# A change to a kernel

A Trainium2 kernel in Tile for eight cores. Each change is traced through the code before it is run; then its result is given, and at the end why.

## The inputs

From the reference program:

~~~python
kernel_name = 'mk_prb_d1_jaxref_r8_4e994b'
_drawn_inputs = setup_float32
def setup_float32(seed: int=0):
    np.random.seed(seed)
    _w = jnp.asarray
    def _L0_attn_setup():
        import jax, jax.numpy as jnp
        import numpy as np
        DIM = 128
        HEADS = 16
        HEAD_DIM = DIM // HEADS
        def get_rope_matrix(seq_len: int, dim: int) -> jnp.ndarray:
            half = dim // 2
            inv_freq = 1.0 / 10000.0 ** (jnp.arange(half, dtype=jnp.float32) / half)
            sinusoid = jnp.arange(seq_len, dtype=jnp.float32)[:, None] * inv_freq[None, :]
            return jnp.concatenate([jnp.cos(sinusoid), jnp.sin(sinusoid)], axis=-1)
        key = jax.random.key(0)
        ks = jax.random.split(key, 6)
        B, T, D = (2, 256, DIM)
        scale = 1.0 / np.sqrt(D)
        return {'x': jax.random.normal(ks[0], (B, T, D), dtype=jnp.float32), 'Wq': jax.random.normal(ks[1], (D, D), dtype=jnp.float32) * scale, 'Wk': jax.random.normal(ks[2], (D, D), dtype=jnp.float32) * scale, 'Wv': jax.random.normal(ks[3], (D, D), dtype=jnp.float32) * scale, 'Wo': jax.random.normal(ks[4], (D, D), dtype=jnp.float32) * scale, 'bo': jax.random.normal(ks[5], (D,), dtype=jnp.float32) * 0.01}
    _L0_attn_in = _L0_attn_setup()
    def _L0_ffn_setup():
        import jax, jax.numpy as jnp
        import numpy as np
        NUM_GEMMS = 8
        HIDDEN = 128
        INTER = 512
        key = jax.random.key(0)
        k_x, k_w1, k_b1, k_w2, k_b2 = jax.random.split(key, 5)
        x = jax.random.normal(k_x, (8, 256, HIDDEN), dtype=jnp.float32)
        s1 = 1.0 / np.sqrt(HIDDEN)
        s2 = 1.0 / np.sqrt(INTER)
        W1 = jax.random.uniform(k_w1, (NUM_GEMMS, INTER, HIDDEN), jnp.float32, -s1, s1)
        b1 = jax.random.uniform(k_b1, (NUM_GEMMS, INTER), jnp.float32, -s1, s1)
        W2 = jax.random.uniform(k_w2, (NUM_GEMMS, HIDDEN, INTER), jnp.float32, -s2, s2)
        b2 = jax.random.uniform(k_b2, (NUM_GEMMS, HIDDEN), jnp.float32, -s2, s2)
        return {'x': x, 'W1': W1, 'b1': b1, 'W2': W2, 'b2': b2}
    _L0_ffn_in = _L0_ffn_setup()
    _d = {'L0_attn_x': _L0_attn_in['x'], 'L0_attn_Wq': _L0_attn_in['Wq'], 'L0_attn_Wk': _L0_attn_in['Wk'], 'L0_attn_Wv': _L0_attn_in['Wv'], 'L0_attn_Wo': _L0_attn_in['Wo'], 'L0_attn_bo': _L0_attn_in['bo'], 'L0_ffn_W1': _L0_ffn_in['W1'], 'L0_ffn_b1': _L0_ffn_in['b1'], 'L0_ffn_W2': _L0_ffn_in['W2'], 'L0_ffn_b2': _L0_ffn_in['b2']}
    _x0 = _d['L0_attn_x']
    _d['L0_attn_x'] = jax.random.normal(jax.random.fold_in(jax.random.key(0), 1), (8, 512, 128), dtype=_x0.dtype)
    del _x0
    return _d
def setup_float32(seed=0):
    import zlib
    import numpy as np
    out = dict(_drawn_inputs(seed))
    spreads = {}
    factors = {'L0_attn_bo': 64.0,
     'L0_ffn_W1': 5.414,
     'L0_ffn_b1': 8.0,
     'L0_ffn_W2': 5.129,
     'L0_ffn_b2': 64.0}
    for name, (base, spread) in spreads.items():
        noise = np.random.default_rng([zlib.crc32(name.encode()), seed]).standard_normal(out[name].shape)
        drawn = base * np.exp(spread * noise) if base else spread * noise
        out[name] = jnp.asarray(drawn.astype(out[name].dtype))
    for name, factor in factors.items():
        out[name] = (out[name] * factor).astype(out[name].dtype)
    return out
def setup_inputs():
    return {k: jnp.asarray(v).astype(jnp.bfloat16) for k, v in setup_float32(0).items()}
~~~

## The kernel

This version passes the check below.

~~~python
import numpy as np
import concourse.bass as bass
import concourse.tile as tile
from concourse import mybir
from concourse.libnrt import ArmIdentity
from concourse.kernels.custom_comms.operand import get_peer_info
ALL = ("core_a", "core_b", "hbm")
T, D, H, HD, C = 512, 128, 16, 8, 4
EPS = 1e-5
BLOCKS = ((0, 256), (256, 128), (384, 128))
GROUP = list(range(8))
def input_shard_spec():
    return {
        "L0_attn_x": (ALL, None, None),
        "L0_ffn_W1": (ALL, None, None),
        "L0_ffn_b1": (ALL, None),
        "L0_ffn_W2": (ALL, None, None),
        "L0_ffn_b2": (ALL, None),
    }
def _rope_gram():
    import ml_dtypes
    half = HD // 2
    inv = (1.0 / 10000.0 ** (np.arange(half, dtype=np.float32) / half)).astype(np.float32)
    ang = np.arange(T, dtype=np.float32)[:, None] * inv[None, :]
    r = np.concatenate([np.cos(ang), np.sin(ang)], axis=-1).astype(np.float64)
    g = np.kron(np.eye(H), r.T @ r)
    hi = g.astype(ml_dtypes.bfloat16)
    lo = (g - hi.astype(np.float64)).astype(ml_dtypes.bfloat16)
    return np.concatenate([hi, lo], axis=1)
def _ident():
    import ml_dtypes
    return np.eye(128).astype(ml_dtypes.bfloat16)
def _send_to_rank0(tc, cc, sem, every, y):
    pa_of = {ArmIdentity(k, n=128).logical: ArmIdentity(k, n=128).pa for k in range(128)}
    for arm in tc.SwitchCoreId([mybir.EngineType.Pool], n=128):
        rank = arm.logical % 8
        root = arm.logical - rank
        if rank:
            to = get_peer_info(arm.pa, pa_of[root])
            cc.remote_dma(
                every[:, rank - 1], y, remote_sem=sem, pid=to.peer_pid, routing_id=to.peer_routing_id,
                dma_engine_mask=to.peer_dma_mask,
            )
        else:
            cc.wait_entry_barrier(synchronizes=[every[:]])
            inc = sum(bin(get_peer_info(pa_of[root + r], arm.pa).peer_dma_mask).count("1") for r in range(1, 8))
            cc.wait_inc(sem, inc, acquire=[every[:]])
def kernel(tc, ins, outs):
    nc = tc.nc
    bf, f32 = mybir.dt.bfloat16, mybir.dt.float32
    ACT = mybir.ActivationFunctionType
    ALU = mybir.AluOpType
    ET = mybir.EngineType
    x = ins["L0_attn_x"][0, :, :].rearrange("(p c) d -> p c d", c=C)
    out = outs[0]
    gram = nc.inline_tensor(_rope_gram(), name="rope_gram")
    eye = nc.inline_tensor(_ident(), name="eye")
    scale = 1.0 / float(np.sqrt(np.float32(HD)))
    with tc.sbuf_pool(name="sb", bufs=1) as sb, tc.psum_pool(name="ps", bufs=3) as ps, tc.psum_pool(
        name="b0", bufs=1
    ) as pb0, tc.psum_pool(name="b1", bufs=1) as pb1:
        every = [sb.tile([128, 7, n // 128 * D], bf, name=f"every{i}") for i, (_, n) in enumerate(BLOCKS)]
        for e in every:
            nc.gpsimd.memset(e[:], 0.0)
        x_sb = sb.tile([128, C, D], bf, name="x_sb")
        ident = sb.tile([128, 128], bf, name="ident")
        wqkv = sb.tile([128, 3, D], bf, name="wqkv")
        gr = sb.tile([128, 2, D], bf, name="gr")
        wo = sb.tile([128, D], bf, name="wo")
        w1 = sb.tile([128, 4, D], bf, name="w1")
        w2 = sb.tile([128, 512], bf, name="w2")
        b1 = sb.tile([128, 4], bf, name="b1")
        brow = sb.tile([1, 2, D], bf, name="brow")
        nc.sync.dma_start(out=x_sb[:, 0:2], in_=x[:, 0:2])
        nc.scalar.dma_start(out=ident[:], in_=eye[:, :])
        nc.sync.dma_start(out=x_sb[:, 2:4], in_=x[:, 2:4])
        nc.scalar.dma_start(out=wqkv[:, 0, :], in_=ins["L0_attn_Wk"][:, :])
        nc.sync.dma_start(out=wqkv[:, 1, :], in_=ins["L0_attn_Wq"][:, :])
        nc.scalar.preload_act_table_set("natural_log_exp_and_others")
        nc.sync.dma_start(out=wqkv[:, 2, :], in_=ins["L0_attn_Wv"][:, :])
        nc.sync.dma_start(out=w2[:], in_=ins["L0_ffn_W2"][0, :, :])
        nc.sync.dma_start(out=w1[:], in_=ins["L0_ffn_W1"][0, :, :].rearrange("(c p) h -> p c h", p=128))
        nc.sync.dma_start(out=gr[:], in_=gram[:, :].rearrange("p (t d) -> p t d", t=2))
        nc.sync.dma_start(out=wo[:], in_=ins["L0_attn_Wo"][:, :])
        with nc.allow_non_contiguous_dma(reason="512 bias values, once"):
            nc.gpsimd.dma_start(out=b1[:], in_=ins["L0_ffn_b1"][0, :].rearrange("(c p) -> p c", p=128))
        nc.gpsimd.dma_start(out=brow[:, 0, :], in_=ins["L0_ffn_b2"][:, :])
        nc.gpsimd.dma_start(out=brow[:, 1, :], in_=ins["L0_attn_bo"][:].rearrange("(o d) -> o d", o=1))
        vpad = sb.tile([128, C, 4, 4, 4, HD], bf, name="vpad")
        onesp = sb.tile([128, 4, 4, HD], bf, name="onesp")
        onesrow = sb.tile([1, 128], bf, name="onesrow")
        epst = sb.tile([128, 1], f32, name="epst")
        mask = sb.tile([128, 4], f32, name="mask")
        xn = sb.tile([128, C, D], bf, name="xn")
        st = sb.tile([128, C, 6], f32, name="st")
        mv = sb.tile([128, C, 2], f32, name="mv")
        lnv = sb.tile([128, C], f32, name="lnv")
        rstd = sb.tile([128, C], f32, name="rstd")
        xnT = sb.tile([128, T], bf, name="xnT")
        kT = sb.tile([128, T], bf, name="kT")
        qm = sb.tile([128, 4, T], bf, name="qm")
        wo2 = sb.tile([128, D], bf, name="wo2")
        wf = sb.tile([128, D], bf, name="wf")
        bias = sb.tile([1, D], bf, name="bias")
        w2T = sb.tile([128, 4, D], bf, name="w2T")
        base = sb.tile([128, C, D], f32, name="base")
        with tc.collective(
            replica_groups=[GROUP], shared_outs=[e[:] for e in every], sems=len(BLOCKS)
        ) as cc, tc.manual_schedule(engines={ET.PE, ET.Activation, ET.DVE}):
            nc.vector.memset(epst[:], EPS)
            nc.vector.memset(onesrow[:], 1.0)
            nc.vector.memset(onesp[:], 0.0)
            for s in range(4):
                nc.vector.memset(onesp[:, s, s, :], 1.0)
            nc.vector.memset(vpad[:], 0.0)
            def stats(hf):
                for c in (2 * hf, 2 * hf + 1):
                    nc.vector.bn_stats(out=st[:, c, :], in_=x_sb[:, c, :])
                for c in (2 * hf, 2 * hf + 1):
                    nc.vector.bn_aggr(out=mv[:, c, :], in_=st[:, c, :])
                cs = slice(2 * hf, 2 * hf + 2)
                nc.scalar.activation(lnv[:, cs], mv[:, cs, 1], ACT.Ln, bias=epst[:])
                nc.scalar.activation(rstd[:, cs], lnv[:, cs], ACT.Exp, scale=-0.5)
            def norm(hf):
                for c in (2 * hf, 2 * hf + 1):
                    nc.vector.tensor_scalar(
                        out=xn[:, c, :], in0=x_sb[:, c, :], scalar1=mv[:, c, 0:1], scalar2=rstd[:, c : c + 1],
                        op0=ALU.subtract, op1=ALU.mult,
                    )
            def transp(hf):
                xnT_ps = pb1.tile([128, 256], bf, tag="b1", name="xnT_ps")
                for i in range(2):
                    nc.tensor.transpose(xnT_ps[:, i * 128 : (i + 1) * 128], xn[:, 2 * hf + i, :], ident[:])
                return xnT_ps
            def hs(hf):
                return slice(hf * 256, hf * 256 + 256)
            def projqk(pool, tag, hf):
                qk = pool.tile([128, 2, 256], f32, tag=tag, name="qk_ps")
                for i in range(2):
                    nc.tensor.matmul(qk[:, i, :], wqkv[:, i, :], xnT[:, hs(hf)], start=True, stop=True)
                return qk
            def mask_q(qk, hf, s):
                nc.vector.tensor_scalar(
                    out=qm[:, s, hs(hf)], in0=qk[:, 1, :], scalar1=mask[:, s : s + 1], scalar2=None, op0=ALU.mult
                )
            def projv(hf):
                v_ps = pb1.tile([128, 2, 4, 4, HD], f32, tag="b1", name="v_ps")
                for i in range(2):
                    c = 2 * hf + i
                    nc.tensor.matmul(
                        v_ps[:, i].rearrange("p j s d -> p (j s d)"), xnT[:, c * 128 : (c + 1) * 128],
                        wqkv[:, 2, :], start=True, stop=True,
                    )
                return v_ps
            def put_v(v_ps, hf):
                for s in range(4):
                    nc.vector.tensor_copy(vpad[:, 2 * hf : 2 * hf + 2, :, s, s, :], v_ps[:, :, :, s, :])
            stats(0)
            nc.vector.tensor_reduce(
                out=mask[:], in_=ident[:].rearrange("p (j s d) -> p s j d", j=4, s=4),
                axis=mybir.AxisListType.XY, op=ALU.add,
            )
            norm(0)
            xa = transp(0)
            nc.scalar.copy(xnT[:, 0:256], xa[:])
            qk0 = projqk(pb0, "b0", 0)
            nc.scalar.copy(kT[:, 0:256], qk0[:, 0, :])
            mask_q(qk0, 0, 0)
            v0 = projv(0)
            def step_masks0():
                for s in range(1, 4):
                    mask_q(qk0, 0, s)
                put_v(v0, 0)
            def step_stats1():
                stats(1)
                norm(1)
            def step_x1():
                xb = transp(1)
                nc.vector.tensor_copy(xnT[:, 256:512], xb[:])
            def step_qk1():
                qk1 = projqk(pb1, "b1", 1)
                nc.vector.tensor_copy(kT[:, 256:512], qk1[:, 0, :])
                for s in range(4):
                    mask_q(qk1, 1, s)
            def step_v1():
                put_v(projv(1), 1)
            def step_w2():
                w2T_ps = pb1.tile([128, 4, D], bf, tag="b1", name="w2T_ps")
                for c in range(4):
                    nc.tensor.transpose(w2T_ps[:, c, :], w2[:, c * 128 : (c + 1) * 128], ident[:])
                nc.vector.tensor_copy(w2T[:], w2T_ps[:])
            def step_fold():
                fold = pb1.tile([128, 3, D], f32, tag="b1", name="fold")
                nc.tensor.matmul(fold[:, 0, :], gr[:, 0, :], wo[:], start=True, stop=False)
                nc.tensor.matmul(fold[:, 0, :], gr[:, 1, :], wo[:], start=False, stop=True)
                for c in range(4):
                    nc.tensor.matmul(fold[:, 1, :], w1[:, c, :], w2T[:, c, :], start=(c == 0), stop=(c == 3))
                for c in range(4):
                    nc.tensor.matmul(fold[0:1, 2, :], b1[:, c : c + 1], w2T[:, c, :], start=(c == 0), stop=False)
                for i in range(2):
                    nc.tensor.matmul(fold[0:1, 2, :], onesrow[:, 0:1], brow[:, i, :], start=False, stop=(i == 1))
                nc.vector.tensor_copy(wo2[:], fold[:, 0, :])
                nc.vector.tensor_copy(wf[:], fold[:, 1, :])
                nc.vector.tensor_copy(bias[:], fold[0:1, 2, :])
            def step_ffn():
                f_ps = pb1.tile([128, C, D], f32, tag="b1", name="f_ps")
                for c in range(C):
                    nc.tensor.matmul(f_ps[:, c, :], xnT[:, c * 128 : (c + 1) * 128], wf[:], start=True, stop=False)
                    nc.tensor.matmul(f_ps[:, c, :], onesrow[:], bias[:], start=False, stop=True)
                nc.vector.tensor_tensor(out=base[:], in0=f_ps[:], in1=x_sb[:], op=ALU.add)
            groups = []
            for b, (n0, n) in enumerate(BLOCKS):
                cw = 2 * 256 // n // 1
                for c0 in range(0, C, cw):
                    for s in range(4):
                        groups.append((b, s, list(range(c0, c0 + cw)), c0 == 0 and s == 0, c0 + cw == C and s == 3))
            accs = {}
            def scores(g):
                b, s, cs, _, _ = g
                n0, n = BLOCKS[b]
                tiles = []
                for jp in range(2):
                    tiles.append(ps.tile([128, 2, len(cs), n], f32, tag="s", name="sps"))
                for jp in range(2):
                    for i, c in enumerate(cs):
                        for jj in range(2):
                            j = 2 * jp + jj
                            nc.tensor.matmul(
                                tiles[jp][:, jj, i, :],
                                kT[32 * j : 32 * j + 32, c * 128 : (c + 1) * 128],
                                qm[32 * j : 32 * j + 32, s, n0 : n0 + n],
                                start=True, stop=True, tile_position=(32 * j, 0),
                            )
                pts = []
                for jp in range(2):
                    pt = sb.tile([128, 2, len(cs), n], bf, tag="pt", bufs=6, name="pt")
                    nc.scalar.activation(pt[:], tiles[jp][:], ACT.Exp, scale=scale)
                    pts.append(pt)
                return pts
            def pv(g, pts):
                b, s, cs, first, last = g
                n = BLOCKS[b][1]
                if b not in accs:
                    pool, tag = (pb0, "b0") if b % 2 == 0 else (pb1, "b1")
                    accs[b] = pool.tile([128, 2, n], f32, tag=tag, name="acc")
                acc = accs[b]
                for i, c in enumerate(cs):
                    for kind in range(2):
                        for j in range(4):
                            lhsT = vpad[:, c, j, s] if kind == 0 else onesp[:, s]
                            nc.tensor.matmul(
                                acc[32 * j : 32 * j + 32, kind, :],
                                lhsT.rearrange("p q d -> p (q d)"),
                                pts[j // 2][:, j % 2, i, :],
                                start=first and i == 0 and kind == 0,
                                stop=last and i == len(cs) - 1,
                                skip_group_check=True,
                                tile_position=(0, 32 * j),
                            )
            def epilogue(b):
                n0, n = BLOCKS[b]
                k = n // 128
                acc = accs[b]
                rt = sb.tile([128, n], f32, tag=f"rt{b}", name="rt")
                onT = sb.tile([128, n], bf, tag=f"onT{b}", name="onT")
                if b == len(BLOCKS) - 1:
                    lt = sb.tile([128, n], f32, tag="lt", name="lt")
                    nc.scalar.activation(lt[:], acc[:, 1, :], ACT.Ln)
                    nc.scalar.activation(rt[:], lt[:], ACT.Exp, scale=-1.0)
                else:
                    nc.vector.reciprocal(rt[:], acc[:, 1, :])
                nc.vector.tensor_tensor(out=onT[:], in0=acc[:, 0, :], in1=rt[:], op=ALU.mult)
                yp = acc[:, 1, :].rearrange("p (c d) -> p c d", c=k)
                y = sb.tile([128, k, D], bf, tag=f"y{b}", name="y")
                def rest():
                    for c in range(k):
                        nc.tensor.matmul(
                            yp[:, c, :], onT[:, c * 128 : (c + 1) * 128], wo2[:], start=True, stop=True,
                            skip_group_check=True,
                        )
                    c0 = n0 // 128
                    nc.vector.tensor_tensor(out=y[:], in0=yp, in1=base[:, c0 : c0 + k, :], op=ALU.add)
                    yf = y[:].rearrange("p c d -> p (c d)")
                    _send_to_rank0(tc, cc, cc.sems[b], every[b], yf)
                    dst = out[:, :, :].rearrange("r (p c) d -> p r (c d)", c=C)[:, :, n0 // 128 * D : (n0 // 128 + k) * D]
                    nc.scalar.dma_start(out=dst[:, 0, :], in_=yf)
                    nc.sync.dma_start(out=dst[:, 1:8, :], in_=every[b][:])
                return rest
            steps = {
                0: [step_masks0],
                1: [step_stats1, step_x1],
                2: [step_qk1],
                3: [step_v1],
                4: [step_w2],
                5: [step_fold],
                6: [step_ffn],
            }
            prev = None
            later = {}
            for gi, g in enumerate(groups):
                pts = scores(g)
                for f in later.pop(gi, []):
                    f()
                for f in steps.get(gi, []):
                    f()
                if prev is not None:
                    pv(*prev)
                    if prev[0][4]:
                        rest = epilogue(prev[0][0])
                        later.setdefault(gi + 2, []).append(rest)
                prev = (g, pts)
            pv(*prev)
            epilogue(prev[0][0])()
~~~

## The check

Each version is built for the chip and then run in the instruction-level simulator with its race detector on. The run must end, and the outputs must be finite and agree with the reference within bounds. A version can fail by a data race, a semaphore race, a deadlock, NaN or inf, wrong values, a read of memory that it has not written, or a refusal by the build. The simulator fills memory that was never written with NaN and refuses most reads of bytes that still belong to an earlier tile. Tile gives a tile its slot at its first write; tiles of one tag take their slots in the order in which the code first writes them, while other ready work may be reordered; a deadlock over slots is found when the kernel is built.

## Change 1, to the kernel above

~~~diff
--- before.py
+++ after.py
@@ -7,8 +7,9 @@
 ALL = ("core_a", "core_b", "hbm")
 T, D, H, HD, C = 512, 128, 16, 8, 4
 EPS = 1e-5
-BLOCKS = ((0, 256), (256, 128), (384, 128))
+BLOCKS = ((0, 0, 128), (2, 0, 64), (2, 64, 128))
 GROUP = list(range(8))
+SAFE = 35.0
 def input_shard_spec():
     return {
         "L0_attn_x": (ALL, None, None),
@@ -27,9 +28,6 @@
     hi = g.astype(ml_dtypes.bfloat16)
     lo = (g - hi.astype(np.float64)).astype(ml_dtypes.bfloat16)
     return np.concatenate([hi, lo], axis=1)
-def _ident():
-    import ml_dtypes
-    return np.eye(128).astype(ml_dtypes.bfloat16)
 def _send_to_rank0(tc, cc, sem, every, y):
     pa_of = {ArmIdentity(k, n=128).logical: ArmIdentity(k, n=128).pa for k in range(128)}
     for arm in tc.SwitchCoreId([mybir.EngineType.Pool], n=128):
@@ -42,153 +40,211 @@
                 dma_engine_mask=to.peer_dma_mask,
             )
         else:
-            cc.wait_entry_barrier(synchronizes=[every[:]])
+            cc.wait_entry_barrier(synchronizes=[every])
             inc = sum(bin(get_peer_info(pa_of[root + r], arm.pa).peer_dma_mask).count("1") for r in range(1, 8))
-            cc.wait_inc(sem, inc, acquire=[every[:]])
+            cc.wait_inc(sem, inc, acquire=[every])
 def kernel(tc, ins, outs):
     nc = tc.nc
     bf, f32 = mybir.dt.bfloat16, mybir.dt.float32
     ACT = mybir.ActivationFunctionType
     ALU = mybir.AluOpType
     ET = mybir.EngineType
+    AX = mybir.AxisListType
+    V = nc.vector
     x = ins["L0_attn_x"][0, :, :].rearrange("(p c) d -> p c d", c=C)
     out = outs[0]
     gram = nc.inline_tensor(_rope_gram(), name="rope_gram")
-    eye = nc.inline_tensor(_ident(), name="eye")
     scale = 1.0 / float(np.sqrt(np.float32(HD)))
     with tc.sbuf_pool(name="sb", bufs=1) as sb, tc.psum_pool(name="ps", bufs=3) as ps, tc.psum_pool(
         name="b0", bufs=1
     ) as pb0, tc.psum_pool(name="b1", bufs=1) as pb1:
-        every = [sb.tile([128, 7, n // 128 * D], bf, name=f"every{i}") for i, (_, n) in enumerate(BLOCKS)]
-        for e in every:
-            nc.gpsimd.memset(e[:], 0.0)
-        x_sb = sb.tile([128, C, D], bf, name="x_sb")
-        ident = sb.tile([128, 128], bf, name="ident")
-        wqkv = sb.tile([128, 3, D], bf, name="wqkv")
-        gr = sb.tile([128, 2, D], bf, name="gr")
-        wo = sb.tile([128, D], bf, name="wo")
-        w1 = sb.tile([128, 4, D], bf, name="w1")
-        w2 = sb.tile([128, 512], bf, name="w2")
-        b1 = sb.tile([128, 4], bf, name="b1")
-        brow = sb.tile([1, 2, D], bf, name="brow")
+        def keep(shape, name, dt=bf):
+            return sb.tile(shape, dt, name=name)
+        x_sb = keep([128, C, D], "x_sb")
+        ident = keep([128, 128], "ident")
+        cen = keep([128, 128], "cen")
+        zero = keep([128, 128], "zero")
+        wqkv = keep([128, 3, D], "wqkv")
+        wc = keep([128, 2, D], "wc")
+        gr = keep([128, 2, D], "gr")
+        wo = keep([128, D], "wo")
+        w1 = keep([128, 4, D], "w1")
+        w2 = keep([128, 512], "w2")
+        b1 = keep([128, 4], "b1")
+        brow = keep([1, 2, D], "brow")
+        every = [keep([128, 7, 2 * D], f"every{i}") for i in range(2)]
+        vpad = keep([128, C, 4, 4, 4, HD], "vpad")
+        onesp = keep([128, 4, 4, HD], "onesp")
+        ones = keep([128, 128], "ones")
+        mask = keep([128, 4], "mask", f32)
+        heads = keep([128, 32], "heads")
+        xT = keep([128, 256], "xT")
+        varb = keep([128, 2], "varb")
+        lnv = keep([128, 2], "lnv", f32)
+        half = keep([128, 2], "half", f32)
+        epst = keep([128, 1], "epst", f32)
+        lnb = keep([128, 256], "lnb", f32)
+        rbs = keep([128, 256], "rbs", f32)
+        xn = keep([128, C, D], "xn")
+        st = keep([128, C, 6], "st", f32)
+        mv = keep([128, C, 2], "mv", f32)
+        rstd = keep([128, C], "rstd", f32)
+        xnT = keep([128, T], "xnT")
+        kT = keep([128, T], "kT")
+        qT = keep([128, T], "qT")
+        qm = keep([128, 4, T], "qm")
+        wo2 = keep([128, D], "wo2")
+        wf = keep([128, D], "wf")
+        bias = keep([1, D], "bias")
+        w2T = keep([128, 4, D], "w2T")
+        base = keep([128, C, D], "base", f32)
+        sq = keep([128, 2, T], "sq")
+        top = keep([64, 1], "top")
+        row = keep([1, 64], "row", f32)
+        worst = keep([1, 1], "worst", f32)
+        flag = keep([1, 1], "flag", mybir.dt.int32)
         nc.sync.dma_start(out=x_sb[:, 0:2], in_=x[:, 0:2])
-        nc.scalar.dma_start(out=ident[:], in_=eye[:, :])
+        nc.gpsimd.memset(ident[:], 0.0)
+        nc.gpsimd.affine_select(
+            out=ident[:], in_=ident[:], compare_op=ALU.not_equal, fill=1.0, base=0, pattern=[[-1, 128]],
+            channel_multiplier=1,
+        )
+        nc.sync.dma_start(out=wqkv[:, 0, :], in_=ins["L0_attn_Wk"][:, :])
+        nc.gpsimd.dma_start(out=wqkv[:, 1, :], in_=ins["L0_attn_Wq"][:, :])
+        nc.scalar.preload_act_table_set("natural_log_exp_and_others")
         nc.sync.dma_start(out=x_sb[:, 2:4], in_=x[:, 2:4])
-        nc.scalar.dma_start(out=wqkv[:, 0, :], in_=ins["L0_attn_Wk"][:, :])
-        nc.sync.dma_start(out=wqkv[:, 1, :], in_=ins["L0_attn_Wq"][:, :])
-        nc.scalar.preload_act_table_set("natural_log_exp_and_others")
         nc.sync.dma_start(out=wqkv[:, 2, :], in_=ins["L0_attn_Wv"][:, :])
         nc.sync.dma_start(out=w2[:], in_=ins["L0_ffn_W2"][0, :, :])
         nc.sync.dma_start(out=w1[:], in_=ins["L0_ffn_W1"][0, :, :].rearrange("(c p) h -> p c h", p=128))
         nc.sync.dma_start(out=gr[:], in_=gram[:, :].rearrange("p (t d) -> p t d", t=2))
         nc.sync.dma_start(out=wo[:], in_=ins["L0_attn_Wo"][:, :])
+        for e in every:
+            nc.gpsimd.memset(e[:], 0.0)
         with nc.allow_non_contiguous_dma(reason="512 bias values, once"):
             nc.gpsimd.dma_start(out=b1[:], in_=ins["L0_ffn_b1"][0, :].rearrange("(c p) -> p c", p=128))
         nc.gpsimd.dma_start(out=brow[:, 0, :], in_=ins["L0_ffn_b2"][:, :])
         nc.gpsimd.dma_start(out=brow[:, 1, :], in_=ins["L0_attn_bo"][:].rearrange("(o d) -> o d", o=1))
-        vpad = sb.tile([128, C, 4, 4, 4, HD], bf, name="vpad")
-        onesp = sb.tile([128, 4, 4, HD], bf, name="onesp")
-        onesrow = sb.tile([1, 128], bf, name="onesrow")
-        epst = sb.tile([128, 1], f32, name="epst")
-        mask = sb.tile([128, 4], f32, name="mask")
-        xn = sb.tile([128, C, D], bf, name="xn")
-        st = sb.tile([128, C, 6], f32, name="st")
-        mv = sb.tile([128, C, 2], f32, name="mv")
-        lnv = sb.tile([128, C], f32, name="lnv")
-        rstd = sb.tile([128, C], f32, name="rstd")
-        xnT = sb.tile([128, T], bf, name="xnT")
-        kT = sb.tile([128, T], bf, name="kT")
-        qm = sb.tile([128, 4, T], bf, name="qm")
-        wo2 = sb.tile([128, D], bf, name="wo2")
-        wf = sb.tile([128, D], bf, name="wf")
-        bias = sb.tile([1, D], bf, name="bias")
-        w2T = sb.tile([128, 4, D], bf, name="w2T")
-        base = sb.tile([128, C, D], f32, name="base")
         with tc.collective(
             replica_groups=[GROUP], shared_outs=[e[:] for e in every], sems=len(BLOCKS)
         ) as cc, tc.manual_schedule(engines={ET.PE, ET.Activation, ET.DVE}):
-            nc.vector.memset(epst[:], EPS)
-            nc.vector.memset(onesrow[:], 1.0)
-            nc.vector.memset(onesp[:], 0.0)
+            V.memset(zero[:], 0.0)
+            V.memset(half[:], -0.5)
+            V.memset(epst[:], EPS)
+            V.memset(ones[:], 1.0)
+            V.memset(onesp[:], 0.0)
             for s in range(4):
-                nc.vector.memset(onesp[:, s, s, :], 1.0)
-            nc.vector.memset(vpad[:], 0.0)
+                V.memset(onesp[:, s, s, :], 1.0)
+            V.memset(heads[:], 0.0)
+            V.memset(vpad[:, 0:2], 0.0)
+            V.tensor_reduce(
+                out=mask[:], in_=ident[:].rearrange("p (j s d) -> p s j d", j=4, s=4), axis=AX.XY, op=ALU.add
+            )
+            with nc.allow_low_precision("0 and 1"):
+                V.tensor_reduce(out=heads[:, 0:H], in_=ident[:].rearrange("p (h d) -> p h d", h=H), axis=AX.X, op=ALU.add)
+            V.tensor_scalar(out=cen[:], in0=ident[:], scalar1=-1.0 / D, scalar2=None, op0=ALU.add)
+            warm = ps.tile([128, 2, 512], f32, tag="s", name="warm")
+            def spin(k, n=128):
+                for _ in range(k):
+                    nc.tensor.matmul(warm[:, 0, 0:n], zero[:], zero[:, 0:n], start=True, stop=True)
+            def hs(hf):
+                return slice(hf * 256, hf * 256 + 256)
+            def cs2(hf):
+                return (2 * hf, 2 * hf + 1)
             def stats(hf):
-                for c in (2 * hf, 2 * hf + 1):
-                    nc.vector.bn_stats(out=st[:, c, :], in_=x_sb[:, c, :])
-                for c in (2 * hf, 2 * hf + 1):
-                    nc.vector.bn_aggr(out=mv[:, c, :], in_=st[:, c, :])
-                cs = slice(2 * hf, 2 * hf + 2)
-                nc.scalar.activation(lnv[:, cs], mv[:, cs, 1], ACT.Ln, bias=epst[:])
-                nc.scalar.activation(rstd[:, cs], lnv[:, cs], ACT.Exp, scale=-0.5)
+                for c in cs2(hf):
+                    V.bn_stats(out=st[:, c, :], in_=x_sb[:, c, :])
+                for c in cs2(hf):
+                    V.bn_aggr(out=mv[:, c, :], in_=st[:, c, :])
             def norm(hf):
-                for c in (2 * hf, 2 * hf + 1):
-                    nc.vector.tensor_scalar(
+                c = slice(2 * hf, 2 * hf + 2)
+                if hf == 0:
+                    nc.scalar.activation(lnv[:], mv[:, c, 1], ACT.Ln, bias=epst[:])
+                    nc.scalar.activation(rstd[:, c], lnv[:], ACT.Exp, scale=-0.5)
+                else:
+                    nc.gpsimd.tensor_scalar(out=rstd[:, c], in0=mv[:, c, 1], scalar1=EPS, scalar2=None, op0=ALU.add)
+                    nc.gpsimd.tensor_tensor(out=rstd[:, c], in0=rstd[:, c], in1=half[:], op=ALU.pow)
+                for c in cs2(hf):
+                    (V if hf == 0 else nc.gpsimd).tensor_scalar(
                         out=xn[:, c, :], in0=x_sb[:, c, :], scalar1=mv[:, c, 0:1], scalar2=rstd[:, c : c + 1],
                         op0=ALU.subtract, op1=ALU.mult,
                     )
+            def put_mask(hf, s):
+                V.tensor_scalar(
+                    out=qm[:, s, hs(hf)], in0=qT[:, hs(hf)], scalar1=mask[:, s : s + 1], scalar2=None, op0=ALU.mult
+                )
+            spin(16)
+            stats(0)
+            V.tensor_copy(varb[:], mv[:, 0:2, 1])
+            xT_ps = ps.tile([128, 256], bf, tag="s", name="xT_ps")
+            for c in range(2):
+                nc.tensor.transpose(xT_ps[:, c * 128 : (c + 1) * 128], x_sb[:, c, :], ident[:])
+            nc.scalar.copy(xT[:], xT_ps[:])
+            wc_ps = ps.tile([128, 2, D], f32, tag="s", name="wc_ps")
+            spin(2)
+            nc.tensor.matmul(wc_ps[:, 0, :], cen[:], wqkv[:, 0, :], start=True, stop=True)
+            nc.scalar.copy(wc[:, 0, :], wc_ps[:, 0, :])
+            nc.tensor.matmul(wc_ps[:, 1, :], cen[:], wqkv[:, 1, :], start=True, stop=True)
+            nc.scalar.copy(wc[:, 1, :], wc_ps[:, 1, :])
+            norm(0)
+            spin(3)
+            qk0 = pb0.tile([128, 2, 256], f32, tag="b0", name="qk0")
+            rb = pb1.tile([128, 256], f32, tag="b1", name="rb")
+            nc.tensor.matmul(qk0[:, 0, :], wc[:, 0, :], xT[:], start=True, stop=True)
+            for c in range(2):
+                nc.tensor.matmul(
+                    rb[:, c * 128 : (c + 1) * 128], varb[:, c : c + 1].broadcast_to([128, 128]), ident[:],
+                    start=True, stop=True,
+                )
+            nc.tensor.matmul(qk0[:, 1, :], wc[:, 1, :], xT[:], start=True, stop=True)
+            nc.scalar.activation(lnb[:], rb[:], ACT.Ln, bias=epst[:])
+            nc.scalar.activation(rbs[:], lnb[:], ACT.Exp, scale=-0.5)
+            V.tensor_tensor(out=kT[:, 0:256], in0=qk0[:, 0, :], in1=rbs[:], op=ALU.mult)
+            V.scalar_tensor_tensor(
+                out=qm[:, 0, 0:256], in0=qk0[:, 1, :], scalar=mask[:, 0:1], in1=rbs[:], op0=ALU.mult, op1=ALU.mult
+            )
+            V.tensor_tensor(out=qT[:, 0:256], in0=qk0[:, 1, :], in1=rbs[:], op=ALU.mult)
+            spin(4)
             def transp(hf):
                 xnT_ps = pb1.tile([128, 256], bf, tag="b1", name="xnT_ps")
-                for i in range(2):
-                    nc.tensor.transpose(xnT_ps[:, i * 128 : (i + 1) * 128], xn[:, 2 * hf + i, :], ident[:])
-                return xnT_ps
-            def hs(hf):
-                return slice(hf * 256, hf * 256 + 256)
-            def projqk(pool, tag, hf):
-                qk = pool.tile([128, 2, 256], f32, tag=tag, name="qk_ps")
-                for i in range(2):
-                    nc.tensor.matmul(qk[:, i, :], wqkv[:, i, :], xnT[:, hs(hf)], start=True, stop=True)
-                return qk
-            def mask_q(qk, hf, s):
-                nc.vector.tensor_scalar(
-                    out=qm[:, s, hs(hf)], in0=qk[:, 1, :], scalar1=mask[:, s : s + 1], scalar2=None, op0=ALU.mult
-                )
+                for i, c in enumerate(cs2(hf)):
+                    nc.tensor.transpose(xnT_ps[:, i * 128 : (i + 1) * 128], xn[:, c, :], ident[:])
+                V.tensor_copy(xnT[:, hs(hf)], xnT_ps[:])
             def projv(hf):
                 v_ps = pb1.tile([128, 2, 4, 4, HD], f32, tag="b1", name="v_ps")
-                for i in range(2):
-                    c = 2 * hf + i
+                for i, c in enumerate(cs2(hf)):
                     nc.tensor.matmul(
                         v_ps[:, i].rearrange("p j s d -> p (j s d)"), xnT[:, c * 128 : (c + 1) * 128],
                         wqkv[:, 2, :], start=True, stop=True,
                     )
-                return v_ps
-            def put_v(v_ps, hf):
                 for s in range(4):
-                    nc.vector.tensor_copy(vpad[:, 2 * hf : 2 * hf + 2, :, s, s, :], v_ps[:, :, :, s, :])
-            stats(0)
-            nc.vector.tensor_reduce(
-                out=mask[:], in_=ident[:].rearrange("p (j s d) -> p s j d", j=4, s=4),
-                axis=mybir.AxisListType.XY, op=ALU.add,
-            )
-            norm(0)
-            xa = transp(0)
-            nc.scalar.copy(xnT[:, 0:256], xa[:])
-            qk0 = projqk(pb0, "b0", 0)
-            nc.scalar.copy(kT[:, 0:256], qk0[:, 0, :])
-            mask_q(qk0, 0, 0)
-            v0 = projv(0)
-            def step_masks0():
-                for s in range(1, 4):
-                    mask_q(qk0, 0, s)
-                put_v(v0, 0)
-            def step_stats1():
+                    V.tensor_copy(vpad[:, 2 * hf : 2 * hf + 2, :, s, s, :], v_ps[:, :, :, s, :])
+            def step_first():
+                put_mask(0, 1)
+                transp(0)
+                put_mask(0, 2)
+                put_mask(0, 3)
+            def step_v0():
+                projv(0)
                 stats(1)
                 norm(1)
-            def step_x1():
-                xb = transp(1)
-                nc.vector.tensor_copy(xnT[:, 256:512], xb[:])
+                V.memset(vpad[:, 2:4], 0.0)
             def step_qk1():
-                qk1 = projqk(pb1, "b1", 1)
-                nc.vector.tensor_copy(kT[:, 256:512], qk1[:, 0, :])
+                qk1 = pb1.tile([128, 2, 256], f32, tag="b1", name="qk1")
+                for i in range(2):
+                    nc.tensor.matmul(qk1[:, i, :], wqkv[:, i, :], xnT[:, 256:512], start=True, stop=True)
+                V.tensor_copy(kT[:, 256:512], qk1[:, 0, :])
+                V.tensor_copy(qT[:, 256:512], qk1[:, 1, :])
+            def step_v1():
+                projv(1)
                 for s in range(4):
-                    mask_q(qk1, 1, s)
-            def step_v1():
-                put_v(projv(1), 1)
+                    put_mask(1, s)
             def step_w2():
                 w2T_ps = pb1.tile([128, 4, D], bf, tag="b1", name="w2T_ps")
                 for c in range(4):
                     nc.tensor.transpose(w2T_ps[:, c, :], w2[:, c * 128 : (c + 1) * 128], ident[:])
-                nc.vector.tensor_copy(w2T[:], w2T_ps[:])
+                V.tensor_copy(w2T[:], w2T_ps[:])
+                V.tensor_tensor(out=sq[:, 0, :], in0=kT[:], in1=kT[:], op=ALU.mult)
+                V.tensor_tensor(out=sq[:, 1, :], in0=qT[:], in1=qT[:], op=ALU.mult)
             def step_fold():
                 fold = pb1.tile([128, 3, D], f32, tag="b1", name="fold")
                 nc.tensor.matmul(fold[:, 0, :], gr[:, 0, :], wo[:], start=True, stop=False)
@@ -198,48 +254,119 @@
                 for c in range(4):
                     nc.tensor.matmul(fold[0:1, 2, :], b1[:, c : c + 1], w2T[:, c, :], start=(c == 0), stop=False)
                 for i in range(2):
-                    nc.tensor.matmul(fold[0:1, 2, :], onesrow[:, 0:1], brow[:, i, :], start=False, stop=(i == 1))
-                nc.vector.tensor_copy(wo2[:], fold[:, 0, :])
-                nc.vector.tensor_copy(wf[:], fold[:, 1, :])
-                nc.vector.tensor_copy(bias[:], fold[0:1, 2, :])
+                    nc.tensor.matmul(fold[0:1, 2, :], ones[0:1, 0:1], brow[:, i, :], start=False, stop=(i == 1))
+                V.tensor_copy(wo2[:], fold[:, 0, :])
+                V.tensor_copy(wf[:], fold[:, 1, :])
+                V.tensor_copy(bias[:], fold[0:1, 2, :])
             def step_ffn():
                 f_ps = pb1.tile([128, C, D], f32, tag="b1", name="f_ps")
                 for c in range(C):
                     nc.tensor.matmul(f_ps[:, c, :], xnT[:, c * 128 : (c + 1) * 128], wf[:], start=True, stop=False)
-                    nc.tensor.matmul(f_ps[:, c, :], onesrow[:], bias[:], start=False, stop=True)
-                nc.vector.tensor_tensor(out=base[:], in0=f_ps[:], in1=x_sb[:], op=ALU.add)
+                    nc.tensor.matmul(f_ps[:, c, :], ones[0:1, :], bias[:], start=False, stop=True)
+                V.tensor_tensor(out=base[:], in0=f_ps[:], in1=x_sb[:], op=ALU.add)
+            def step_norms():
+                n2 = pb1.tile([64, T], f32, tag="b1", name="n2")
+                for i in range(2):
+                    nc.tensor.matmul(
+                        n2[32 * i : 32 * i + 32, :], heads[:], sq[:, i, :], start=True, stop=True,
+                        tile_position=(0, 32 * i), skip_group_check=True,
+                    )
+                with nc.allow_low_precision("a bound"):
+                    V.tensor_reduce(out=top[:], in_=n2[:], axis=AX.X, op=ALU.max)
+            def step_flag():
+                bT = pb1.tile([1, 64], bf, tag="b1", name="bT")
+                nc.tensor.transpose(bT[:], top[:], ident[0:64, 0:64])
+                V.tensor_copy(row[:], bT[:])
+                V.tensor_tensor(out=row[:, 0:32], in0=row[:, 0:32], in1=row[:, 32:64], op=ALU.mult)
+                V.tensor_reduce(out=worst[:], in_=row[:, 0:32], axis=AX.X, op=ALU.max)
+                V.tensor_scalar(
+                    out=flag[:], in0=worst[:], scalar1=(SAFE / scale) ** 2, scalar2=None, op0=ALU.is_le
+                )
+            def safe_attention(tiles, pts):
+                vn = keep([128, C, 128], "vn")
+                hm = keep([128, H], "hm", f32)
+                av = keep([128, T], "av", f32)
+                avb = keep([128, T], "avb")
+                V.tensor_copy(hm[:], heads[:, 0:H])
+                for c in range(C):
+                    for s in range(4):
+                        V.tensor_copy(
+                            vn[:, c].rearrange("p (j s d) -> p j s d", j=4, s=4)[:, :, s, :], vpad[:, c, :, s, s, :]
+                        )
+                V.memset(av[:], 0.0)
+                with tc.For_i(0, H, 1) as h:
+                    qh = keep([128, T], "qh")
+                    V.tensor_scalar(out=qh[:], in0=qT[:], scalar1=hm[:, bass.ds(h, 1)], scalar2=None, op0=ALU.mult)
+                    o = ps.tile([128, T], f32, tag="s", name="o_ps")
+                    for c in range(C):
+                        cols = slice(c * 128, (c + 1) * 128)
+                        sp = pb1.tile([128, T], f32, tag="b1", name="row_ps")
+                        nc.tensor.matmul(sp[:], qh[:, cols], kT[:], start=True, stop=True)
+                        nmx = sb.tile([128, 1], f32, tag="nmx", bufs=2, name="nmx")
+                        rs = sb.tile([128, 1], f32, tag="rs", bufs=2, name="rs")
+                        pr = sb.tile([128, T], bf, tag="pr", bufs=2, name="pr")
+                        V.tensor_reduce(out=nmx[:], in_=sp[:], axis=AX.X, op=ALU.max)
+                        V.tensor_scalar(out=nmx[:], in0=nmx[:], scalar1=-scale, scalar2=None, op0=ALU.mult)
+                        nc.scalar.activation(pr[:], sp[:], ACT.Exp, bias=nmx[:], scale=scale, accum_out=rs[:])
+                        V.reciprocal(rs[:], rs[:])
+                        V.tensor_scalar(out=pr[:], in0=pr[:], scalar1=rs[:], scalar2=None, op0=ALU.mult)
+                        tp = pb1.tile([128, C, 128], bf, tag="b1", name="tp_ps")
+                        prT = sb.tile([128, C, 128], bf, tag="prT", bufs=2, name="prT")
+                        for m in range(C):
+                            nc.tensor.transpose(tp[:, m, :], pr[:, m * 128 : (m + 1) * 128], ident[:])
+                        V.tensor_copy(prT[:], tp[:])
+                        for m in range(C):
+                            nc.tensor.matmul(o[:, cols], vn[:, m, :], prT[:, m, :], start=(m == 0), stop=(m == C - 1))
+                    V.scalar_tensor_tensor(
+                        out=av[:], in0=o[:], scalar=hm[:, bass.ds(h, 1)], in1=av[:], op0=ALU.mult, op1=ALU.add
+                    )
+                V.tensor_copy(avb[:], av[:])
+                yp = pb1.tile([128, C, D], f32, tag="b1", name="ysafe_ps")
+                for c in range(C):
+                    nc.tensor.matmul(yp[:, c, :], avb[:, c * 128 : (c + 1) * 128], wo2[:], start=True, stop=True)
+                V.tensor_tensor(out=base[:], in0=yp[:], in1=base[:], op=ALU.add)
+                V.memset(wo2[:], 0.0)
+                V.memset(qm[:], 0.0)
+                V.memset(accs[0][:, 0, :], 0.0)
+                V.memset(accs[0][:, 1, :], 1.0)
+                for t in tiles:
+                    V.memset(t[:], 0.0)
+                for pt in pts:
+                    V.memset(pt[:], 1.0)
             groups = []
-            for b, (n0, n) in enumerate(BLOCKS):
-                cw = 2 * 256 // n // 1
+            for b, (bc, p0, p1) in enumerate(BLOCKS):
+                cw = 512 // (2 * (p1 - p0))
                 for c0 in range(0, C, cw):
                     for s in range(4):
                         groups.append((b, s, list(range(c0, c0 + cw)), c0 == 0 and s == 0, c0 + cw == C and s == 3))
             accs = {}
             def scores(g):
                 b, s, cs, _, _ = g
-                n0, n = BLOCKS[b]
-                tiles = []
-                for jp in range(2):
-                    tiles.append(ps.tile([128, 2, len(cs), n], f32, tag="s", name="sps"))
+                bc, p0, p1 = BLOCKS[b]
+                n = 2 * (p1 - p0)
+                tiles = [ps.tile([128, 2, len(cs), n], f32, tag="s", name="sps") for _ in range(2)]
                 for jp in range(2):
                     for i, c in enumerate(cs):
                         for jj in range(2):
                             j = 2 * jp + jj
+                            q = qm[32 * j : 32 * j + 32, s, bc * 128 : bc * 128 + 256]
                             nc.tensor.matmul(
-                                tiles[jp][:, jj, i, :],
+                                tiles[jp][:, jj, i, :].rearrange("p (c q) -> p c q", c=2),
                                 kT[32 * j : 32 * j + 32, c * 128 : (c + 1) * 128],
-                                qm[32 * j : 32 * j + 32, s, n0 : n0 + n],
+                                q.rearrange("p (c q) -> p c q", c=2)[:, :, p0:p1],
                                 start=True, stop=True, tile_position=(32 * j, 0),
                             )
+                return tiles
+            def exps(g, tiles):
                 pts = []
-                for jp in range(2):
-                    pt = sb.tile([128, 2, len(cs), n], bf, tag="pt", bufs=6, name="pt")
-                    nc.scalar.activation(pt[:], tiles[jp][:], ACT.Exp, scale=scale)
+                for t in tiles:
+                    pt = sb.tile(list(t.shape), bf, tag="pt", bufs=6, name="pt")
+                    nc.scalar.activation(pt[:], t[:], ACT.Exp, scale=scale)
                     pts.append(pt)
                 return pts
             def pv(g, pts):
                 b, s, cs, first, last = g
-                n = BLOCKS[b][1]
+                n = 2 * (BLOCKS[b][2] - BLOCKS[b][1])
                 if b not in accs:
                     pool, tag = (pb0, "b0") if b % 2 == 0 else (pb1, "b1")
                     accs[b] = pool.tile([128, 2, n], f32, tag=tag, name="acc")
@@ -258,56 +385,62 @@
                                 tile_position=(0, 32 * j),
                             )
             def epilogue(b):
-                n0, n = BLOCKS[b]
-                k = n // 128
+                bc, p0, p1 = BLOCKS[b]
+                w = p1 - p0
+                n = 2 * w
                 acc = accs[b]
-                rt = sb.tile([128, n], f32, tag=f"rt{b}", name="rt")
-                onT = sb.tile([128, n], bf, tag=f"onT{b}", name="onT")
+                rt = keep([128, n], f"rt{b}", f32)
+                onT = keep([128, n], f"onT{b}")
                 if b == len(BLOCKS) - 1:
-                    lt = sb.tile([128, n], f32, tag="lt", name="lt")
+                    lt = keep([128, n], "lt", f32)
                     nc.scalar.activation(lt[:], acc[:, 1, :], ACT.Ln)
                     nc.scalar.activation(rt[:], lt[:], ACT.Exp, scale=-1.0)
                 else:
-                    nc.vector.reciprocal(rt[:], acc[:, 1, :])
-                nc.vector.tensor_tensor(out=onT[:], in0=acc[:, 0, :], in1=rt[:], op=ALU.mult)
-                yp = acc[:, 1, :].rearrange("p (c d) -> p c d", c=k)
-                y = sb.tile([128, k, D], bf, tag=f"y{b}", name="y")
+                    V.reciprocal(rt[:], acc[:, 1, :])
+                V.tensor_tensor(out=onT[:], in0=acc[:, 0, :], in1=rt[:], op=ALU.mult)
                 def rest():
-                    for c in range(k):
+                    yp = (pb0 if b % 2 == 0 else pb1).tile([128, 2, D], f32, tag=f"b{b % 2}", name="y_ps")
+                    y = keep([128, 2, D], f"y{b}")
+                    for c in range(2):
                         nc.tensor.matmul(
-                            yp[:, c, :], onT[:, c * 128 : (c + 1) * 128], wo2[:], start=True, stop=True,
-                            skip_group_check=True,
+                            yp[p0:p1, c, :], onT[:, c * w : (c + 1) * w], wo2[:], start=True, stop=True,
+                            skip_group_check=True, tile_position=(0, p0),
                         )
-                    c0 = n0 // 128
-                    nc.vector.tensor_tensor(out=y[:], in0=yp, in1=base[:, c0 : c0 + k, :], op=ALU.add)
-                    yf = y[:].rearrange("p c d -> p (c d)")
-                    _send_to_rank0(tc, cc, cc.sems[b], every[b], yf)
-                    dst = out[:, :, :].rearrange("r (p c) d -> p r (c d)", c=C)[:, :, n0 // 128 * D : (n0 // 128 + k) * D]
+                    V.tensor_tensor(out=y[p0:p1], in0=yp[p0:p1], in1=base[p0:p1, bc : bc + 2, :], op=ALU.add)
+                    yf = y[p0:p1].rearrange("p c d -> p (c d)")
+                    box = every[min(b, 1)]
+                    _send_to_rank0(tc, cc, cc.sems[b], box[p0:p1], yf)
+                    dst = out[:, :, :].rearrange("r (p c) d -> p r (c d)", c=C)[p0:p1, :, bc * D : (bc + 2) * D]
                     nc.scalar.dma_start(out=dst[:, 0, :], in_=yf)
-                    nc.sync.dma_start(out=dst[:, 1:8, :], in_=every[b][:])
+                    nc.sync.dma_start(out=dst[:, 1:8, :], in_=box[p0:p1])
                 return rest
             steps = {
-                0: [step_masks0],
-                1: [step_stats1, step_x1],
-                2: [step_qk1],
-                3: [step_v1],
-                4: [step_w2],
-                5: [step_fold],
-                6: [step_ffn],
+                0: ([step_first], []),
+                1: ([step_v0], [lambda: transp(1)]),
+                2: ([step_qk1], [step_v1]),
+                3: ([step_w2], [step_fold]),
+                4: ([step_ffn], [step_norms]),
+                5: ([step_flag], []),
             }
             prev = None
             later = {}
+            safe = None
             for gi, g in enumerate(groups):
-                pts = scores(g)
-                for f in later.pop(gi, []):
-                    f()
-                for f in steps.get(gi, []):
+                tiles = scores(g)
+                if gi == 8:
+                    with tc.If(safe == 0):
+                        safe_attention(tiles, prev[1])
+                pts = exps(g, tiles)
+                if gi == 6:
+                    safe = nc.values_load(flag[0:1, 0:1], min_val=0, max_val=1)
+                for f in later.pop(gi, []) + steps.get(gi, ([], []))[0]:
                     f()
                 if prev is not None:
                     pv(*prev)
                     if prev[0][4]:
-                        rest = epilogue(prev[0][0])
-                        later.setdefault(gi + 2, []).append(rest)
+                        later.setdefault(gi + 2, []).append(epilogue(prev[0][0]))
+                for f in steps.get(gi, ([], []))[1]:
+                    f()
                 prev = (g, pts)
             pv(*prev)
             epilogue(prev[0][0])()
~~~

### Trace

1. Diff in order.
 - `BLOCKS` becomes (column chunk, p0, p1), with `SAFE` added.
 - The DRAM identity goes; Pool builds `ident`.
 - `_send_to_rank0` takes APs.
 - New SBUF names, among others: `cen`, `zero`, `wc`, `heads`, `xT`, `varb`, `half`, `ones`, `lnb`, `rbs`, `qT`, `sq`, `top`, `row`, `worst`, `flag`.
 - Two `every` boxes replace three.
 - PSUM tag `s` gains `warm`, `xT_ps`, `wc_ps`; `b0` has `qk0`; `b1` has `rb`.
 - `norm(1)` moves to Pool.
 - `step_norms`, `step_flag` and a guarded `safe_attention` are added.
 - Score queries become a two-chunk partition slice.
 - `rest` takes its own PSUM tile and writes partitions p0:p1.

2. Identity. `memset(ident, 0.0)`, then `affine_select` with base 0, pattern -1, multiplier 1: the value is p - i, not_equal keeps 0, and equality fills 1. `cen` = ident - 1/128 holds 127/128 and -1/128, both exact in bf16. It is symmetric, so `matmul(cen, wqkv)` gives the centred weight, and `wc.T @ xT` equals W.T(x - mean).

3. Does `rb` hold the right factor? lhsT is `varb[:, c:c+1].broadcast_to([128,128])`, rhs `ident`: out[m,n] = varb[n], the variance of the token in column n. ACT makes exp(-0.5 ln(var+eps)). `varb` in bf16 costs at most about 0.1% in the factor, on rows that go to bf16 anyway. `kT`, `qT` and `qm[:,0]` each take one PSUM operand (`qk0`) and `rbs` from SBUF, inside the skill's limit of one PSUM tensor input. Values hold.

4. Startup slots. Tag `s` has 3 slots of 4 KiB (2 banks), so 6 banks; b0 and b1 add one each: 8. `warm` takes slot 1, `xT_ps` 2, `wc_ps` 3. The last `warm` write is `spin(4)`, before group 0. Group 0 needs two slots: `xT_ps` is freed by `copy(xT)`, `wc_ps` by the second `copy(wc)`. The next tile can have `warm`'s slot. `zero` is the first DVE memset, so the spins read written bytes.

5. Could the in-order queues lock at startup? ACT runs copy xT, copy wc twice, Ln/Exp for `norm(0)`, then Ln of `rb`. PE needs `cen`, which DVE writes before `stats(0)`. DVE's `norm(0)` waits for ACT's `rstd`, which follows the wc copies, which need PE, `cen` and the `wqkv` loads. `rb` needs `varb`, before `norm(0)` on DVE. No edge points backwards.

6. Groups by hand. Block 0: n=256, cw=2, so gi 0..7. Blocks 1 and 2: n=128, cw=4, so gi 8..11 and 12..15. Every score tile is [128,2,512] floats: bank jj of tile jp. Row tiles j=2jp+jj land each in a separate bank, so within a group two row tiles never share one.

7. Readiness. gi=1 reads `qm[:,1,0:256]`, put at gi=0; gi=2 and 3 read masks 2 and 3, also from gi=0. pv(g0) at gi=1 follows `step_v0`, which fills `vpad[:,0:2]`. gi=4 reads `kT[256:512]`, written at gi=2. pv(g4) at gi=5 reads `vpad[:,2:4]`: zeroed at gi=1, filled by `step_v1` at gi=2. gi=8 reads `qm[:,:,256:512]`, written in `step_v1`. `sq` (gi=3) precedes `step_norms` (gi=4); `wf` and `bias` (gi=3) precede `step_ffn` (gi=4).

8. Pool's `norm(1)`: `rstd[:,2:4]` = (var+eps)^(-0.5) through `ALU.pow` with `half`, all SBUF, so the no-PSUM rule is kept. `half` was memset at the start; `mv[:,2:4]` comes from `stats(1)` just before. In-place reuse across partition-matched Pool operations stays within each core's own partitions. The Trainium skill does not say whether Pool carries pow in this form, so that point stays unproved.

9. Accumulator slots. b0: `qk0`, then acc0 at gi=1, `y_ps` for block 0 at gi=10 (after `onT` at gi=8), then acc2 at gi=13, then the final `y_ps`. b1: the steps end with `bT` at gi=5, acc1 at gi=9, `y_ps` at gi=14 after epilogue(1) at gi=12. Each first write follows its predecessor's last reader in program order, so no slot cycle forms.

10. The bound. `heads[:,0:16]` sums squares per head and the other columns are zero. `n2` is [64,512] f32, exactly one bank; i=0 and 1 write quadrants 0 and 1, so each start clears only its own. `top` [64,1] is transposed to [1,64], products pair k with q head by head. The limit is (35·2.828)² ≈ 9800. With normal x and weights scaled by 1/√128, per-head squared norms are about 8 and rarely above 40; the product stays well under the limit. So flag=1 and `If(safe == 0)` is not taken.

11. Does the untraversed branch still break the build? Its tiles need slots. Group 8 holds two `s` slots; `o_ps` takes the third, free since group 7's exps precede it. `row_ps`, `tp_ps` and `ysafe_ps` alternate on b1, each read before the next write, and acc1 is not begun until gi=9. `accs[0]` exists with its readers still ahead. `flag` is written at gi=5, loaded at gi=6, tested at gi=8. If it were taken, `wo2`=0, unit denominators and `base` carrying the answer would stay finite.

12. Tail. Block 2: p0=64, w=64. The output `yp[64:128]` has `tile_position=(0,64)`, matching its start partition; `onT[:, c*64:...]` supplies 64 columns. DVE's `y`, `yp` and `base` all start at 64. The store slices `out` at [64:128, :, 256:512], matching token p*4+c with c=2,3. The union of the three blocks covers all 128 partitions and four chunks.

13. Could blocks 1 and 2 collide in `every[1]`? The boxes are `box[0:64]` and `box[64:128]`, with `cc.sems[1]` and `cc.sems[2]`: disjoint bytes, separate counts. Each remote source is 64 rows by 256, equal to `box[p0:p1][:, rank-1]`. The increment still follows the engine mask, not rows. The zeroing memset precedes the collective, and `synchronizes=[every]` names each half.

14. Weighing: no step found a fault. The riskiest new access is the guarded writing of `accs[0]`, `pts` and `tiles`; `tc.If(safe == 0)` closes it for these inputs, and the free third `s` slot closes its build. What remains is builder acceptance of Pool pow and the nested loop. The version is expected to pass.

Verdict before the run: it passes the check (chance of passing: 75 in 100).

### Result

The version passed the check.

## Why change 1 passed

A near version read memory that it had not written, or went out of bounds:

~~~text
concourse.bass_interp.WorkerFailure: Worker process crashed during simulation: 1 (exit code 1), 2 (exit code 1), 3 (exit code 1), 4 (exit code 1), 5 (exit code 1), 6 (exit code 1), 7 (exit code 1), 8 (exit code 1)
Worker 1 raised RuntimeError: Attempt to read data for sbuf tensor vpad_120 (id: 20) accessed memory that's partially uninitialized
(The other workers' errors are in this exception's `raised`, and on stderr.)
~~~

From that version to this one (the hunks that bear on the fault; 5 others are left out):

~~~diff
--- before.py
+++ after.py
@@ -134,5 +136,5 @@
                 V.memset(onesp[:, s, s, :], 1.0)
             V.memset(heads[:], 0.0)
-            V.memset(every[0][:], 0.0)
+            V.memset(vpad[:, 0:2], 0.0)
             V.tensor_reduce(
                 out=mask[:], in_=ident[:].rearrange("p (j s d) -> p s j d", j=4, s=4), axis=AX.XY, op=ALU.add
@@ -222,4 +228,5 @@
                 stats(1)
                 norm(1)
+                V.memset(vpad[:, 2:4], 0.0)
             def step_qk1():
                 qk1 = pb1.tile([128, 2, 256], f32, tag="b1", name="qk1")
~~~

The place where the near version broke is `vpad`. `put`-style copies in `projv` write only `vpad[:, 2 * hf : 2 * hf + 2, :, s, s, :]`, 4 of the 16 (s, slot) blocks for each j. `pv` takes `vpad[:, c, j, s]` whole as lhsT, four slots of `HD`, three of them never copied to. The earlier kernel covered them with `nc.vector.memset(vpad[:], 0.0)`.

The change splits that into `V.memset(vpad[:, 0:2], 0.0)`, before the first group, and `V.memset(vpad[:, 2:4], 0.0)` in `step_v0`, at gi=1. The first half precedes `projv(0)` and pv(g0), both at gi=1. The second precedes `projv(1)` at gi=2 and pv(g4) at gi=5, the first use of chunks 2 and 3.

The near version had neither line; in its place DVE cleared `every[0]`. Its run ended with `vpad_120` "partially uninitialized", which fits diagonal blocks written and the rest not. The message does not name the reader; likely it is the first matmul of pv(g0).

The deciding rule comes from the message and the check: bytes that nothing wrote may not be read by a plain matmul as its lhsT. The moves of `norm` between engines do not bear on it.

On a chip. No chip run of this version is shown, and a pass in the simulator leaves that open.

The trace in hindsight. Step 7 decides it, but incompletely: it orders the `vpad` accesses and names the zeroing of `vpad[:,2:4]`, never the memset of `vpad[:, 0:2]`.

False in step 7: "`step_v0`, which fills `vpad[:,0:2]`". It writes 4 of 16 blocks per j; the memset supplies the other 12.

False in step 11: "unit denominators". In the taken branch (not run), pv(g7) still adds onto the preset 1: 2 chunks × 128 keys = 256, so s=3 rows get 257, and blocks 1 and 2 get 4 × 128 = 512. These are still finite.

The result settles, for the build and simulator, step 8's doubt over Pool `ALU.pow` and, for the build alone, step 14's over the loop nested in the `If`. Step 14 ranks the guarded branch above `vpad`.

To carry over. When a whole-tile memset is split or moved, compare the slice each matmul reads with the slices the copies write, and find for every remaining block the memset that precedes the first read.
